# A change to a kernel

A Trainium2 kernel in Tile for eight cores. Each change is traced through the code before it is run; then its result is given, and at the end why.

## The inputs

From the reference program:

~~~python
kernel_name = 'mk_adaln_d1_jaxref_r8_61d2ea'
~~~

The reference program's inputs, by name, type and shape, before any split over the cores:

~~~text
L0_attn_x: bfloat16 [4, 512, 128]
L0_attn_Wd_q_w: bfloat16 [128, 64]
L0_attn_Wd_q_b: bfloat16 [64]
L0_attn_Wu_q_w: bfloat16 [64, 128]
L0_attn_Wu_q_b: bfloat16 [128]
L0_attn_Wq_r_w: bfloat16 [64, 128]
L0_attn_Wq_r_b: bfloat16 [128]
L0_attn_Wk_r_w: bfloat16 [128, 128]
L0_attn_Wk_r_b: bfloat16 [128]
L0_attn_Wd_kv_w: bfloat16 [128, 64]
L0_attn_Wd_kv_b: bfloat16 [64]
L0_attn_Wu_k_w: bfloat16 [64, 128]
L0_attn_Wu_k_b: bfloat16 [128]
L0_attn_Wu_v_w: bfloat16 [64, 128]
L0_attn_Wu_v_b: bfloat16 [128]
L0_attn_Wo_w: bfloat16 [128, 128]
L0_attn_Wo_b: bfloat16 [128]
L0_ffn_Wg: bfloat16 [128, 8]
L0_ffn_W1: bfloat16 [8, 128, 512]
L0_ffn_b1: bfloat16 [8, 512]
L0_ffn_W2: bfloat16 [8, 512, 128]
L0_ffn_b2: bfloat16 [8, 128]
L0_c: bfloat16 [4, 128]
L0_wmod: bfloat16 [128, 768]
~~~

## The kernel

This version passes the check below.

~~~python
from contextlib import ExitStack
import numpy as np
import concourse.bass as bass
from concourse import mybir
from concourse.libnrt import PhysicalAddress, get_dma_mask_from_physical, logical_to_physical_core_id
F32, BF, F16, I32 = mybir.dt.float32, mybir.dt.bfloat16, mybir.dt.float16, mybir.dt.int32
ALU = mybir.AluOpType
ACT = mybir.ActivationFunctionType
AX = mybir.AxisListType
GROUP = [list(range(8))]
D, S, NQ, H, HD, E, FF = 128, 512, 256, 16, 8, 8, 512
TOPK = 512
NT = 64
SLACK = 0.125
SAFE = 80.0
FOLDED = (1, 3, 5, 7)
WARM1, WARM2 = 10, 0
def input_shard_spec():
    return {"L0_attn_x": (("core_a", "core_b"), None, None), "L0_c": (("core_a", "core_b"), None)}
def _consts():
    import ml_dtypes
    p = np.arange(128)
    hb = (p[:, None] // 8 == p[None, :] // 8).astype(float)
    oz = np.zeros((128, 4, 32))
    for r in range(4):
        oz[:, r, 8 * r : 8 * r + 8] = 1
    drop = np.eye(128) - (p[:, None] == 127)
    c16 = np.concatenate([hb, oz.reshape(128, 128), drop], 1).astype(np.float16)
    rmask = ((p[:, None] // 8) % 4 == np.arange(4)[None]).astype(np.float32)
    hmask = (p[:, None] // 8 == np.arange(16)[None]).astype(np.float32)
    c32 = np.concatenate([rmask, hmask], 1).astype(np.float32)
    pos = np.arange(S, dtype=np.float32)
    ang = pos * np.float32(1.0 / 64)
    cs, sn = np.cos(ang), np.sin(ang)
    rope = np.stack([cs - 1, cs - 1, -sn, sn])
    rope = rope.astype(np.float32)
    rope = np.ascontiguousarray(rope.reshape(4, 2, 128, 2).transpose(0, 1, 3, 2)).reshape(4, S)
    sel = np.zeros((4, 32))
    sel[0, 0] = sel[1, 1] = sel[2, 0] = sel[3, 1] = 1
    iota = np.repeat(np.arange(1, NT + 1)[:, None], 8, 1).reshape(1, -1)
    iota = np.broadcast_to(iota, (128, NT * 8)).astype(ml_dtypes.bfloat16)
    return c16, c32, rope, sel.astype(np.float16), iota
def kernel(tc, ins, outs):
    nc = tc.nc
    pe, act, dve, pool, sp = nc.tensor, nc.scalar, nc.vector, nc.gpsimd, nc.sync
    A = {k[len("L0_") :]: v for k, v in ins.items()}
    out = outs[0]
    c16_h, c32_h, rope_h, sel_h, iota_h = _consts()
    c16_d = nc.inline_tensor(c16_h, name="k_c16")
    c32_d = nc.inline_tensor(c32_h, name="k_c32")
    rope_d = nc.inline_tensor(rope_h, name="k_rope")
    sel_d = nc.inline_tensor(sel_h, name="k_sel")
    iota_d = nc.inline_tensor(iota_h, name="k_iota")
    row = lambda ap: ap[:].rearrange("(o n) -> o n", o=1)
    with ExitStack() as es:
        sb = es.enter_context(tc.sbuf_pool(name="sb", bufs=1))
        def T(shape, dt, name):
            return sb.tile(shape, dt, name=name)
        region = ExitStack()
        region.enter_context(tc.manual_schedule())
        col = lambda ap: ap[:].rearrange("(n o) -> n o", o=1)
        xt = T([128, 4, 128], BF, "xt")
        sp.dma_start(out=xt[:].rearrange("p (h n) d -> p h n d", h=2), in_=A["attn_x"][0].rearrange("(h p n) d -> p h n d", p=128, n=2))
        act.preload_act_table_set("natural_log_exp_and_others")
        wmod = T([128, 768], BF, "wmod")
        act.dma_start(out=wmod[:], in_=A["wmod"][:, :])
        wq2 = T([64, 2, 128], BF, "wq2")
        act.dma_start(out=wq2[:, 1, :], in_=A["attn_Wu_q_w"][:, :])
        ident = T([128, 128], F16, "ident")
        pool.memset(ident[:], 0.0)
        pool.affine_select(out=ident[:], in_=ident[:], pattern=[[-1, 128]], compare_op=ALU.not_equal, fill=1.0, base=0, channel_multiplier=1)
        ccol = T([128, 1], BF, "ccol")
        bdc = T([128, 1], BF, "bdc")
        bcol = T([128, 4], BF, "bcol")
        with nc.allow_non_contiguous_dma(reason="single columns"):
            pool.dma_start(out=ccol[:], in_=A["c"][:, :].rearrange("o d -> d o"))
            pool.dma_start(out=bdc[0:64, :], in_=col(A["attn_Wd_q_b"]))
            for i, k in enumerate(("Wq_r_b", "Wu_q_b", "Wu_v_b", "Wk_r_b")):
                pool.dma_start(out=bcol[:, i : i + 1], in_=col(A["attn_" + k]))
                if i == 1:
                    pool.dma_start(out=bdc[64:128, :], in_=col(A["attn_Wd_kv_b"]))
        b1x = T([128, 3, FF], BF, "b1x")
        last = T([1, 128], F16, "last")
        ones16 = T([128, 128], F16, "ones16")
        dve.memset(ones16[:], 1.0)
        eps = T([128, 1], F32, "eps")
        dve.memset(eps[:], 1e-5)
        onesb = T([128, 256], BF, "onesb")
        dve.memset(onesb[:], 1.0)
        brw = T([128, 3, 128], BF, "brw")
        dve.memset(brw[:, 0, :], 1.0078125 / TOPK / NT)
        dve.memset(brw[:, 1, :], -1.359375 / 2048 / NT)
        dve.memset(brw[:, 2, :], 1.359375 / 2048)
        dve.memset(b1x[:], 0.0)
        wd = T([128, 128], BF, "wd")
        sp.dma_start(out=wd[:, 0:64], in_=A["attn_Wd_q_w"][:, :])
        sp.dma_start(out=wd[:, 64:128], in_=A["attn_Wd_kv_w"][:, :])
        wkv = T([128, 2, 128], BF, "wkv")
        sp.dma_start(out=wkv[64:128, 0, :], in_=A["attn_Wu_k_w"][:, :])
        wkr = T([128, 128], BF, "wkr")
        sp.dma_start(out=wkr[:], in_=A["attn_Wk_r_w"][:, :])
        sp.dma_start(out=wq2[:, 0, :], in_=A["attn_Wq_r_w"][:, :])
        sp.dma_start(out=wkv[64:128, 1, :], in_=A["attn_Wu_v_w"][:, :])
        c32 = T([128, 20], F32, "c32")
        sp.dma_start(out=c32[:], in_=c32_d[:, :])
        rmask, hmask = c32[:, 0:4], c32[:, 4:20]
        c16 = T([128, 384], F16, "c16")
        sp.dma_start(out=c16[:], in_=c16_d[:, :])
        hb, oz, drop = c16[:, 0:128], c16[:, 128:256], c16[:, 256:384]
        rope = T([4, S], F32, "rope")
        sp.dma_start(out=rope[:], in_=rope_d[:, :])
        sel = T([4, 32], F16, "sel")
        sp.dma_start(out=sel[:], in_=sel_d[:, :])
        wo = T([128, 128], BF, "wo")
        sp.dma_start(out=wo[:], in_=A["attn_Wo_w"][:, :])
        bo = T([1, 128], BF, "bo")
        sp.dma_start(out=bo[:], in_=row(A["attn_Wo_b"]))
        w1 = T([128, E, FF], BF, "w1")
        w2 = T([128, E, 4, 128], BF, "w2")
        b1e = T([1, FF], BF, "b1e")
        sp.dma_start(out=b1e[:], in_=A["ffn_b1"][7:8, :])
        sp.dma_start(out=b1x[127:128], in_=A["ffn_b1"][1:6:2, :].rearrange("(o e) f -> o e f", o=1))
        b1r = T([32, 128], BF, "b1r")
        sp.dma_start(out=b1r[:], in_=A["ffn_b1"][:, :].rearrange("e (c f) -> (e c) f", f=128))
        for i in range(2):
            e = slice(4 * i, 4 * i + 4)
            sp.dma_start(out=w1[:, e, :], in_=A["ffn_W1"][e].rearrange("e d f -> d e f"))
        for i in range(2):
            e = slice(4 * i, 4 * i + 4)
            sp.dma_start(out=w2[:, e], in_=A["ffn_W2"][e].rearrange("e (c p) h -> p e c h", p=128))
        wg = T([128, E], BF, "wg")
        sp.dma_start(out=wg[:], in_=A["ffn_Wg"][:, :])
        b2 = T([E, 128], BF, "b2")
        sp.dma_start(out=b2[:], in_=A["ffn_b2"][:, :])
        iota = T([128, NT, 8], BF, "iota")
        sp.dma_start(out=iota[:].rearrange("p a b -> p (a b)"), in_=iota_d[:, :])
        pid_pool = nc.gpsimd.partition_id()
        off_pool = nc.gpsimd.snap((pid_pool % 2) * NQ)
        nhalf_pool = nc.gpsimd.snap((pid_pool % 2) * 2)
        xof = T([128, 2, 128], F32, "xof")
        hr = T([128, NQ], F16, "hr")
        w1x = T([128, E, FF], F16, "w1x")
        mx1 = T([128, 128], F16, "mx1")
        vz = T([128, 4, H, 32], F16, "vz")
        KT = T([128, S], F16, "KT")
        QM = T([128, 4, NQ], F16, "QM")
        KT0 = T([32, S], F16, "KT0")
        QM0 = T([32, NQ], F16, "QM0")
        modc = T([128, 4], F32, "modc")
        gab = T([128, 2, 128], F16, "gab")
        wog = T([128, 128], F16, "wog")
        bog = T([1, 128], F16, "bog")
        b2g = T([128, 128], F16, "b2g")
        w2g = T([128, E, 4, 128], F16, "w2g")
        b1c = T([128, 32], F32, "b1c")
        flag = T([1, 1], I32, "flag")
        attnT = T([128, NQ], F16, "attnT")
        MM = dict(skip_group_check=True)
        bq = T([128, 1], F32, "bq")
        gr = T([128, 256], F32, "gr")
        bvc = T([128, 1], F16, "bvc")
        zbs = T([128, 1], F16, "zbs")
        sa16 = T([128, 1], F16, "sa16")
        zk = T([128, 4], F16, "zk")
        z4 = T([128, 4], F16, "z4")
        ropeq = T([4, NQ], F32, "ropeq")
        scc = T([128, 128], F16, "scc")
        hT = T([128, S], F16, "hT")
        wkc = T([128, 128], F16, "wkc")
        wqc = T([128, 132], F16, "wqc")
        wvc = T([128, 128], F16, "wvc")
        sq = T([128, S + NQ], BF, "sq")
        og = T([128, 8, 256], BF, "og")
        qf = T([128, NQ], F16, "qf")
        attn = ExitStack()
        pA = attn.enter_context(tc.psum_pool(name="pA", bufs=1))
        nd = pA.tile([128, 512], F32, name="nd")
        aux = pA.tile([128, 512], F32, name="aux")
        num, den = nd[:, 0:NQ], nd[:, NQ : 2 * NQ]
        pools = {}
        ppool = attn.enter_context(tc.sbuf_pool(name="pp", bufs=5))
        SC = lambda g: (pools["p1"] if g % 2 else pA).tile([128, 1536], F32, name="sc")
        units = [(4 * j + r, half) for r in (1, 2, 3, 0) for half in range(2) for j in (1, 2, 3, 0)]
        groups = [units[i : i + 3] for i in range(0, len(units), 3)]
        first = set()
        def scores(g, fill=512):
            us, sc = groups[g], SC(g)
            if fill:
                pe.matmul(sc[:, 0:fill], lhsT=ident[:], rhs=hT[:, 0:fill], start=True, stop=True, **MM)
            for t in range(2):
                for i, (h, half) in enumerate(us):
                    j, r = h // 4, h % 4
                    kt = 2 * half + t
                    kk, qq = (KT[32 * j : 32 * j + 32], QM[32 * j : 32 * j + 32, r, :]) if h else (KT0, QM0[:])
                    pe.matmul(sc[:, 512 * i + 256 * t : 512 * i + 256 * t + 256], lhsT=kk[:, 128 * kt : 128 * kt + 128], rhs=qq, start=True, stop=True, tile_position=(32 * j, 0), **MM)
            return sc
        pts, pss = {}, {}
        def exps(g, sc):
            w = 512 * len(groups[g])
            pt = ppool.tile([128, 1536], BF, name="pt")
            act.activation(pt[:, 0:w], sc[:, 0:w], ACT.Exp, scale=1.0 / 12)
            pts[g] = pt
        def sums(g):
            n = len(groups[g])
            ps = ppool.tile([128, 3, NQ], BF, name="ps")
            pv = pts[g][:, 0 : 512 * n].rearrange("p (i t q) -> p i t q", i=n, t=2)
            dve.tensor_tensor(ps[:, 0:n, :], pv[:, :, 0, :], pv[:, :, 1, :], ALU.add)
            pss[g] = ps
        def values(b, part):
            for k, which in (((0, 0), (1, 0)), ((0, 1),))[part]:
                for u in range(4 * b, 4 * b + 4):
                    (h, half), (g, i) = units[u], divmod(u, 3)
                    j, r = h // 4, h % 4
                    kt = 2 * half + k
                    st_ = j not in first
                    first.add(j)
                    lhsT, rhs, dst = (vz[:, kt, h, :], pts[g][:, 512 * i + 256 * k : 512 * i + 256 * k + 256], num) if which == 0 else (oz[:, 32 * r : 32 * r + 32], pss[g][:, i, :], den)
                    pe.matmul(dst[32 * j : 32 * j + 32, :], lhsT=lhsT, rhs=rhs, start=st_, stop=b == 7, tile_position=(0, 32 * j), **MM)
        with tc.psum_pool(name="p0", bufs=1) as p0:
            pid_pe = nc.tensor.partition_id()
            off_pe = nc.tensor.snap((pid_pe % 2) * NQ)
            B = [p0.tile([128, 512], F32, name=f"B{i}") for i in range(3)]
            wdp, wqp, wkp, wvp = B[0][:, 0:128], B[0][:, 256:388], aux[:, 256:384], B[0][:, 0:128]
            modp, bqp, zbp, bvp = B[1][:, 0:4], B[1][:, 8:9], B[1][:, 9:10], B[0][:, 400:401]
            htp = [nd[:, 0:256], B[2][:, 0:256]]
            ktp, qtp, vp = [B[2][:, 0:256], nd[:, 0:256]], aux[:, 0:256], aux
            pe.matmul(B[0][:, 401:402], lhsT=ident[:], rhs=ident[:, 0:1], start=True, stop=True, **MM)
            dum0 = SC(0)
            def keep(n):
                for _ in range(n):
                    pe.matmul(dum0[:, 0:256], lhsT=ident[:], rhs=onesb[:], start=True, stop=True, **MM)
            keep(10)
            sce = T([128, 1], F32, "sce")
            act.activation(sce[:], ccol[:], ACT.Exp, scale=-1.0)
            st = T([128, 4, 6], F32, "st")
            mv = T([128, 4, 2], F32, "mv")
            scr = T([128, 1], F32, "scr")
            ccf = T([128, 1], F32, "ccf")
            scf = T([128, 1], F32, "scf")
            sc1 = T([128, 1], F16, "sc1")
            agg = lambda n: dve.bn_aggr(mv[:, n, :], st[:, n, :])
            dve.bn_stats(st[:, 0, :], xt[:, 0, :])
            dve.bn_stats(st[:, 1, :], xt[:, 1, :])
            agg(0)
            dve.bn_stats(st[:, 2, :], xt[:, 2, :])
            agg(1)
            dve.bn_stats(st[:, 3, :], xt[:, 3, :])
            agg(2)
            dve.tensor_copy(ccf[:], ccol[:])
            agg(3)
            dve.tensor_scalar(sce[:], sce[:], 1.0, None, ALU.add)
            pe.matmul(wdp, lhsT=wd[:], rhs=ident[:], start=True, stop=True, **MM)
            keep(2)
            wdT = T([128, 128], F16, "wdT")
            lnv = T([128, 4], F32, "lnv")
            act.activation(lnv[:], mv[:, :, 1], ACT.Ln, bias=eps[:], scale=1.0)
            rs = T([128, 4], F32, "rs")
            act.activation(rs[:], lnv[:], ACT.Exp, scale=-0.5)
            act.activation(wdT[:], wdp, ACT.Copy)
            dve.reciprocal(scr[:], sce[:])
            dve.tensor_scalar(scf[:], ccf[:], scr[:], None, ALU.mult)
            dve.tensor_copy(sc1[:], scf[:])
            act.activation(scc[:], ones16[:], ACT.Copy, scale=scf[:])
            xn = T([128, 4, 128], F16, "xn")
            def norm(n):
                dve.tensor_scalar(xn[:, n, :], xt[:, n, :], mv[:, n, 0:1], rs[:, n : n + 1], ALU.subtract, ALU.mult)
                pe.matmul(htp[n // 2][:, 128 * (n % 2) : 128 * (n % 2) + 128], lhsT=xn[:, n, :], rhs=ident[:], start=True, stop=True, **MM)
            for i, j in enumerate((0, 1, 3, 4)):
                pe.matmul(modp[:, i : i + 1], lhsT=wmod[:, 128 * j : 128 * j + 128], rhs=sc1[:], start=True, stop=i % 2 == 0, **MM)
                if i % 2:
                    pe.matmul(modp[:, i : i + 1], lhsT=ident[:], rhs=ones16[:, 0:1], start=False, stop=True, **MM)
            norm(2)
            norm(3)
            keep(2)
            dve.tensor_copy(modc[:], modp)
            pe.matmul(wkp, lhsT=wdT[64:128, :], rhs=wkv[64:128, 0, :], start=True, stop=False, **MM)
            pe.matmul(wkp, lhsT=ident[:], rhs=wkr[:], start=False, stop=True, **MM)
            norm(0)
            norm(1)
            for i in range(2):
                pe.matmul(wqp[:, 0:128], lhsT=wdT[0:64, :], rhs=wq2[:, i, :], start=i == 0, stop=i == 1, **MM)
            for o, c in ((128, slice(0, 2)), (130, slice(1, 2)), (131, slice(0, 1))):
                pe.matmul(wqp[:, o : o + c.stop - c.start], lhsT=wdT[0:64, :], rhs=wq2[:, 0, c], start=True, stop=True, **MM)
            act.activation(hT[:, 256:512], htp[1], ACT.Copy, scale=modc[:, 1:2])
            act.activation(wkc[:], wkp, ACT.Copy)
            act.activation(wqc[:], wqp, ACT.Copy)
            dve.tensor_copy(sa16[:], modc[:, 0:1])
            dve.tensor_scalar(hT[:, 0:256], htp[0], modc[:, 1:2], None, ALU.mult)
            pool.memset(vz[:], 0.0)
            pool.tensor_copy(xof[:], xt[:, bass.ds(nhalf_pool, 2), :])
            for z, w in ((zk, wkr), (z4, ident)):
                pool.tensor_copy(z[:, 0:2], w[:, 0:2])
                pool.tensor_copy(z[:, 2:3], w[:, 1:2])
                pool.tensor_copy(z[:, 3:4], w[:, 0:1])
            pool.tensor_copy(ropeq[:], rope[:, bass.ds(off_pool, NQ)])
            qown = hT[:, bass.ds(off_pe, NQ)]
            for i in range(2):
                pe.matmul(bqp, lhsT=wq2[:, i, :], rhs=bdc[0:64, :], start=i == 0, stop=False, **MM)
            pe.matmul(zbp, lhsT=wq2[:, 0, :], rhs=bdc[0:64, :], start=False, stop=False, **MM)
            for i in range(2):
                pe.matmul(bqp, lhsT=ident[:], rhs=bcol[:, i : i + 1], start=False, stop=False, **MM)
            pe.matmul(zbp, lhsT=ident[:], rhs=bcol[:, 0:1], start=False, stop=True, **MM)
            pe.matmul(ktp[1], lhsT=wkc[:], rhs=hT[:, 256:512], start=True, stop=True, **MM)
            pe.matmul(ktp[0], lhsT=wkc[:], rhs=hT[:, 0:256], start=True, stop=True, **MM)
            pe.matmul(bqp, lhsT=wqc[:, 0:128], rhs=sa16[:], start=False, stop=True, **MM)
            pe.matmul(qtp, lhsT=wqc[:, 0:128], rhs=qown, start=True, stop=True, **MM)
            pe.matmul(wvp, lhsT=wdT[64:128, :], rhs=wkv[64:128, 1, :], start=True, stop=True, **MM)
            keep(4)
            dve.tensor_copy(bq[:], bqp)
            act.activation(KT[:, 0:256], ktp[0], ACT.Copy)
            act.activation(KT[:, 256:512], ktp[1], ACT.Copy)
            dve.tensor_copy(zbs[:], zbp)
            dve.tensor_scalar(QM[:, 1, :], qtp, bq[:], rmask[:, 1:2], ALU.add, ALU.mult)
            act.activation(wvc[:], wvp, ACT.Copy)
            sc0 = scores(0, 0)
            exps(0, sc0)
            pe.matmul(bvp, lhsT=wkv[64:128, 1, :], rhs=bdc[64:128, :], start=True, stop=False, **MM)
            pe.matmul(bvp, lhsT=ident[:], rhs=bcol[:, 2:3], start=False, stop=False, **MM)
            pe.matmul(bvp, lhsT=wvc[:], rhs=sa16[:], start=False, stop=True, **MM)
            dve.tensor_scalar(qf[:], qtp, bq[:], None, ALU.add)
            dve.tensor_copy(bvc[:], bvp)
            for r in (2, 3, 0):
                pool.tensor_scalar(QM[:, r, :], qf[:], rmask[:, r : r + 1], None, ALU.mult)
        with attn, tc.psum_pool(name="p1", bufs=1) as p1:
            pools["p1"] = p1
            scs = [sc0, scores(1)]
            for i, j in enumerate((2, 5)):
                pe.matmul(nd[:, 128 * i : 128 * i + 128], lhsT=scc[:], rhs=wmod[:, 128 * j : 128 * j + 128], start=True, stop=True, **MM)
            dve.tensor_copy(gr[:], nd[:, 0:256])
            for n in range(4):
                pe.matmul(vp[:, 128 * n : 128 * n + 128], lhsT=hT[:, 128 * n : 128 * n + 128], rhs=wvc[:], start=True, stop=True, **MM)
            for n in range(4):
                vzn = vz[:, n].rearrange("p h m -> p (h m)")
                vzv = bass.AP(vzn.tensor, vzn.offset, [list(vzn.ap[0]), [128, 4], [40, 4], [1, 8]])
                dve.tensor_copy(vzv, vp[:, 128 * n : 128 * n + 128].rearrange("p (j r d) -> p j r d", j=4, r=4))
            zt = T([4, S + NQ], F16, "zt")
            zb = T([4, 2], F32, "zb")
            nm = T([128, 2], F32, "nm")
            bad = T([128, 1], BF, "bad")
            bof = T([1, 128], F32, "bof")
            gm = T([128, 256], F32, "gm")
            gs = T([128, 256], F32, "gs")
            def rope_zk():
                for i, (w, z) in enumerate(((wqc[:, 128:132], zbs[:]), (zk[:], bcol[:, 3:4]))):
                    pe.matmul(nd[0:4, i : i + 1], lhsT=z4[:], rhs=z, start=True, stop=False, **MM)
                    pe.matmul(nd[0:4, i : i + 1], lhsT=w, rhs=sa16[:], start=False, stop=True, **MM)
                pe.matmul(aux[0:4, :], lhsT=zk[:], rhs=hT[:], start=True, stop=True, **MM)
                dve.tensor_copy(zb[:], nd[0:4, 0:2])
                dve.scalar_tensor_tensor(zt[:, 0:S], aux[0:4, :], zb[:, 1:2], rope[:], ALU.add, ALU.mult)
            def rope_zq():
                pe.matmul(aux[0:4, 0:NQ], lhsT=wqc[:, 128:132], rhs=qown, start=True, stop=True, **MM)
                dve.scalar_tensor_tensor(zt[:, S:], aux[0:4, 0:NQ], zb[:, 0:1], ropeq[:], ALU.add, ALU.mult)
            def rope_k():
                pe.matmul(aux[0:32, :], lhsT=sel[:], rhs=zt[:, 0:S], start=True, stop=True, **MM)
                dve.tensor_tensor(KT0[:], aux[0:32, :], KT[0:32, :], ALU.add)
            def rope_q():
                pe.matmul(aux[0:32, 0:NQ], lhsT=sel[:], rhs=zt[:, S:], start=True, stop=True, **MM)
                pe.matmul(aux[0:1, 256:384], lhsT=bvc[:], rhs=wo[:], start=True, stop=True, **MM)
                pe.matmul(aux[:, 384:416], lhsT=b1r[:], rhs=ident[0:32, 0:32], start=True, stop=True, **MM)
                dve.tensor_tensor(QM0[:], aux[0:32, 0:NQ], QM[0:32, 0, :], ALU.add)
                dve.tensor_tensor(bof[:], aux[0:1, 256:384], bo[:], ALU.add)
                dve.tensor_copy(b1c[:], aux[:, 384:416])
            def fold_wo():
                pool.tensor_tensor(wog[:], wo[:], gab[:, 0, :], ALU.mult)
                pool.tensor_tensor(bog[:], bof[:], gab[0:1, 0, :], ALU.mult)
            def squares():
                pool.tensor_tensor(sq[:, 0:S], KT[:], KT[:], ALU.mult)
                pool.tensor_tensor(sq[:, S:], qf[:], qf[:], ALU.mult)
            def squares0k():
                pool.tensor_tensor(sq[0:8, 0:S], KT0[0:8, :], KT0[0:8, :], ALU.mult)
            def squares0q():
                pool.tensor_tensor(sq[0:8, S:], QM0[0:8, :], QM0[0:8, :], ALU.mult)
            def norm_k():
                pe.matmul(aux[:], lhsT=hb, rhs=sq[:, 0:S], start=True, stop=True, **MM)
                dve.reduce_max(nm[:, 0:1], aux[:], axis=AX.X)
            def norm_q():
                pe.matmul(aux[:, 0:NQ], lhsT=hb, rhs=sq[:, S:], start=True, stop=True, **MM)
                dve.reduce_max(nm[:, 1:2], aux[:, 0:NQ], axis=AX.X)
                dve.tensor_scalar(bad[:], nm[:, 0:1], nm[:, 1:2], float((12 * SAFE) ** 2), ALU.mult, ALU.is_ge)
            def guard():
                pe.matmul(aux[:, 0:1], lhsT=ones16[:], rhs=bad[:], start=True, stop=True, **MM)
                dve.tensor_copy(flag[:], aux[0:1, 0:1])
            def gates():
                pool.tensor_scalar(gs[:], gr[:], 0.0, 2.0, ALU.is_ge, ALU.mult)
                pool.tensor_scalar(gs[:], gs[:], -1.0, None, ALU.add)
                pool.tensor_tensor(gm[:], gs[:], gr[:], ALU.mult)
                pool.tensor_scalar(gm[:], gm[:], 0.25, None, ALU.max)
                pool.tensor_tensor(gab[:].rearrange("p a b -> p (a b)"), gs[:], gm[:], ALU.mult)
            def zero_og():
                pool.memset(og[:], 0.0)
            def fold_w2(e):
                pool.tensor_tensor(w2g[:, e], w2[:, e], gab[:, 1:2, :].to_broadcast([128, 4, 128]), ALU.mult)
            def fold_b2():
                pool.memset(b2g[:], 0.0)
                pool.tensor_tensor(b2g[0:E, :], b2[:], gab[0:E, 1, :], ALU.mult)
            def mod_w1():
                pool.memset(hr[:], 1.0)
                pool.memset(last[:], 0.0)
                pool.memset(last[:, 127:128], 1.0)
                pool.tensor_scalar(mx1[:, 0:127], drop[:, 0:127], modc[:, 3:4], None, ALU.mult)
                pool.tensor_copy(mx1[:, 127:128], modc[:, 2:3])
            def fold_w1(i, dst=aux[:]):
                pe.matmul(dst, lhsT=mx1[:], rhs=w1[:, FOLDED[i], :], start=True, stop=i < 3, **MM)
                if i < 2:
                    dve.tensor_tensor(w1x[:, FOLDED[i], :], dst, b1x[:, i, :], ALU.add)
            def fold_w1_last():
                for i in (2, 3):
                    fold_w1(i, wx[:, 512 * i - 1024 : 512 * i - 512])
                pe.matmul(wx[:, 512:1024], lhsT=last[:], rhs=b1e[:], start=False, stop=True, **MM)
            w1f = [lambda i=i: fold_w1(i) for i in range(2)]
            w2f = [lambda e=e: fold_w2(e) for e in range(E)]
            extra = [[mod_w1, squares, gates], [rope_zk], [rope_zq], [rope_k, squares0k], [rope_q, squares0q, fold_wo], [w1f[0], w2f[0], w2f[1], zero_og], [w1f[1]], [norm_k], [norm_q], [guard, fold_b2, w2f[2], w2f[3], w2f[4]], [w2f[5], w2f[6], w2f[7]]]
            after = {2: 0, 3: 1, 4: 2, 6: 3, 7: 4, 8: 5, 10: 6}
            pend = []
            fill = [512, 320, 320, 192, 0, 128, 128, 128, 320]
            for g, us in enumerate(groups):
                if g:
                    exps(g, scs[g])
                    sums(g - 1)
                while pend:
                    values(pend.pop(), 1)
                if g in after:
                    values(after[g], 0)
                    pend.append(after[g])
                for f in extra[g]:
                    f()
                if g + 2 < len(groups):
                    scs.append(scores(g + 2, fill[g]))
            wx = SC(1)
            fold_w1_last()
            fl = nc.values_load(flag[0:1, 0:1], min_val=0, max_val=256)
            values(6, 1)
            sums(10)
            act.activation(w1x[:, FOLDED[3], :], wx[:, 512:1024], ACT.Copy)
            values(7, 0)
            values(7, 1)
            dve.tensor_tensor(w1x[:, FOLDED[2], :], wx[:, 0:512], b1x[:, 2, :], ALU.add)
            with tc.If(fl > 0):
                with tc.sbuf_pool(name="sp3", bufs=1) as s3:
                    ps = SC(1)
                    sps, sc3, num3, den3 = ps[:, 0:512], ps[:, 512:768], ps[:, 1024:1280], ps[:, 1280:1536]
                    dve.tensor_copy(KT[0:8, :], KT0[0:8, :])
                    dve.tensor_copy(QM[0:32, 0, :], QM0[:])
                    qall = s3.tile([128, NQ], F16, name="qall")
                    dve.tensor_tensor(qall[:], QM[:, 0, :], QM[:, 1, :], ALU.add)
                    dve.tensor_tensor(qall[:], qall[:], QM[:, 2, :], ALU.add)
                    dve.tensor_tensor(qall[:], qall[:], QM[:, 3, :], ALU.add)
                    vt = s3.tile([128, 4, 128], F16, name="vt")
                    for n in range(4):
                        vzn = vz[:, n].rearrange("p h m -> p (h m)")
                        vzv = bass.AP(vzn.tensor, vzn.offset, [list(vzn.ap[0]), [128, 4], [40, 4], [1, 8]])
                        dve.tensor_copy(vt[:, n, :].rearrange("p (j r d) -> p j r d", j=4, r=4), vzv)
                    hcol = s3.tile([128, 1], F32, name="hcol")
                    mx = s3.tile([128, 2], F32, name="mx")
                    mh = s3.tile([128, 2, 128], BF, name="mh")
                    qh = s3.tile([128, NQ], F16, name="qh")
                    pt3 = s3.tile([128, NQ], BF, name="pt3")
                    rd3 = s3.tile([128, NQ], F32, name="rd3")
                    acc3 = s3.tile([128, NQ], F32, name="acc3")
                    dve.memset(acc3[:], 0.0)
                    with tc.For_i(0, H, 1) as h:
                        dve.tensor_copy(hcol[:], hmask[:, bass.ds(h, 1)])
                        dve.tensor_scalar(qh[:], qall[:], hcol[:], None, ALU.mult)
                        for qt in range(2):
                            pe.matmul(sps, lhsT=qh[:, 128 * qt : 128 * qt + 128], rhs=KT[:], start=True, stop=True, **MM)
                            dve.reduce_max(mx[:, qt : qt + 1], sps, axis=AX.X)
                            dve.tensor_scalar(mh[:, qt, :], ident[:], mx[:, qt : qt + 1], -1.0, ALU.mult, ALU.mult)
                        for kt in range(4):
                            for qt in range(2):
                                q = slice(128 * qt, 128 * qt + 128)
                                pe.matmul(sc3[:, q], lhsT=KT[:, 128 * kt : 128 * kt + 128], rhs=qh[:, q], start=True, stop=False, **MM)
                                pe.matmul(sc3[:, q], lhsT=ones16[:], rhs=mh[:, qt, :], start=False, stop=True, **MM)
                            act.activation(pt3[:], sc3, ACT.Exp, scale=1.0 / 12)
                            pe.matmul(num3, lhsT=vt[:, kt, :], rhs=pt3[:], start=kt == 0, stop=kt == 3, **MM)
                            pe.matmul(den3, lhsT=ones16[:], rhs=pt3[:], start=False, stop=kt == 3, **MM)
                        dve.reciprocal(rd3[:], den3)
                        dve.scalar_tensor_tensor(rd3[:], num3, hcol[:], rd3[:], ALU.mult, ALU.mult)
                        dve.tensor_tensor(acc3[:], acc3[:], rd3[:], ALU.add)
                    dve.tensor_copy(num, acc3[:])
                    dve.memset(den, 1.0)
            dum = SC(0)
            def warm(n, dst=dum):
                for _ in range(n):
                    pe.matmul(dst[:, 0:256], lhsT=ident[:], rhs=hT[:, 0:256], start=True, stop=True, **MM)
            x1p = aux[:, 0:NQ]
            for n in range(2):
                pe.matmul(x1p[:, 128 * n : 128 * n + 128], lhsT=onesb[0:1, 0:128], rhs=bog[:], start=n == 0, stop=False, **MM)
            warm(5)
            dens = T([128, NQ], F32, "dens")
            for n in range(2):
                q = slice(128 * n, 128 * n + 128)
                act.activation(dens[:, q], den[:, q], ACT.Ln)
            for n in range(2):
                q = slice(128 * n, 128 * n + 128)
                act.activation(dens[:, q], dens[:, q], ACT.Exp, scale=-1.0)
                dve.tensor_tensor(attnT[:, q], num[:, q], dens[:, q], ALU.mult)
            for n in range(2):
                q = slice(128 * n, 128 * n + 128)
                pe.matmul(x1p[:, q], lhsT=attnT[:, q], rhs=wog[:], start=False, stop=True, **MM)
            x1 = T([128, 2, 128], F32, "x1")
            dve.tensor_tensor(x1[:].rearrange("p n d -> p (n d)"), x1p, xof[:].rearrange("p n d -> p (n d)"), ALU.add)
            warm(WARM1)
        with tc.psum_pool(name="p4", bufs=1) as p4:
            HP = lambda shape, dt=F32: p4.tile(shape, dt, name="hp", bufs=3)
            MS = lambda shape: p4.tile(shape, F32, name="ms", bufs=1)
            ypb = [p4.tile([128, 512], F32, name=f"yp{i}") for i in range(4)]
            yp = lambda e, n: ypb[(0, 0, 1, 1, 3, 2, 0, 1)[e]][:, 256 * (e in (1, 3)) + 128 * n : 256 * (e in (1, 3)) + 128 * n + 128]
            st2 = T([128, 2, 6], F32, "st2")
            mv2 = T([128, 2, 2], F32, "mv2")
            for n in range(2):
                dve.bn_stats(st2[:, n, :], x1[:, n, :])
            for n in range(2):
                dve.bn_aggr(mv2[:, n, :], st2[:, n, :])
            ln2 = T([128, 2], F32, "ln2")
            act.activation(ln2[:], mv2[:, :, 1], ACT.Ln, bias=eps[:], scale=1.0)
            rs2 = T([128, 2], F32, "rs2")
            act.activation(rs2[:], ln2[:], ACT.Exp, scale=-0.5)
            act.preload_act_table_set("gelu_and_others")
            xn2 = T([128, 2, 128], F16, "xn2")
            h2 = T([128, NQ], F16, "h2")
            wm = MS([128, 256])
            warm(WARM2, wm)
            h2p = [HP([128, 128]) for _ in range(2)]
            lgp = HP([128, 2, E])
            for n in range(2):
                dve.tensor_scalar(xn2[:, n, :], x1[:, n, :], mv2[:, n, 0:1], rs2[:, n : n + 1], ALU.subtract, ALU.mult)
                pe.matmul(h2p[n][:], lhsT=xn2[:, n, :], rhs=ident[:], start=True, stop=True, **MM)
            warm(2, wm)
            for n in range(2):
                q = slice(128 * n, 128 * n + 128)
                dve.tensor_scalar(h2[:, q], h2p[n][:], modc[:, 3:4], modc[:, 2:3], ALU.mult, ALU.add)
                act.activation(hr[0:127, q], h2p[n][0:127, :], ACT.Copy)
                pe.matmul(lgp[:, n, :], lhsT=h2[:, q], rhs=wg[:], start=True, stop=True, **MM)
            lg = T([128, E, 2], F32, "lg")
            dve.tensor_copy(lg[:], lgp[:].rearrange("p n e -> p e n"))
            lx = T([128, 8, 2], F32, "lx")
            with tc.collective(replica_groups=GROUP, shared_outs=[lx[:]], sems=1) as cc:
                (recv,) = cc.sems
                cc.remote_dma_broadcast_einops(lx[:], lg[:], remote_sem=recv, rearrange="R p S n -> S p R n")
                cc.wait_inc(recv, 16, acquire=[lx[:]])
            gt = T([128, E, 2], F32, "gt")
            mk = T([128, 8, 2], F32, "mk")
            msk = T([128, 8, 2], F32, "msk")
            rr = [T([128, 16], F32, f"rr{i}") for i in range(3)]
            db = [T([128, 16], BF, f"db{i}") for i in range(3)]
            nn = [T([128, 1], F32, f"nn{i}") for i in range(3)]
            lxf = lx[:].rearrange("p r n -> p (r n)")
            def bracket():
                pn = T([128, 2], BF, "pn")
                scrap = T([128, 16], F32, "scrap")
                dve.tensor_scalar(scrap[:], lxf, 1e-20, 0.0, ALU.max, ALU.add, accum_out=pn[:, 0:1])
                dve.tensor_scalar(scrap[:], lxf, 0.0, 0.0, ALU.min, ALU.add, accum_out=pn[:, 1:2])
                br = MS([128, 2])
                pe.matmul(br[:, 0:1], lhsT=brw[:, 0, :], rhs=pn[:, 0:1], start=True, stop=False, **MM)
                pe.matmul(br[:, 0:1], lhsT=brw[:, 1, :], rhs=pn[:, 1:2], start=False, stop=True, **MM)
                pe.matmul(br[:, 1:2], lhsT=brw[:, 2, :], rhs=pn[:, 1:2], start=True, stop=True, **MM)
                rw = T([128, 1], F32, "rw")
                dve.reciprocal(rw[:], br[:, 0:1])
                lo = T([128, 1], F32, "lo")
                dve.tensor_scalar(db[0][:], lxf, br[:, 1:2], rw[:], ALU.subtract, ALU.mult)
                dve.tensor_copy(lo[:], br[:, 1:2])
                return lambda: dve.tensor_scalar(rr[0][:], lxf, lo[:], rw[:], ALU.subtract, ALU.mult)
            def search(it, *hooks):
                cnt = MS([128, NT])
                for v0 in (0, 8):
                    ind = T([128, NT, 8], BF, f"ind{v0}")
                    dve.tensor_tensor(ind[:], db[it][:, v0 : v0 + 8].unsqueeze(1).to_broadcast([128, NT, 8]), iota[:], ALU.is_ge)
                    for v in range(8):
                        pe.matmul(cnt[:], lhsT=ones16[:], rhs=ind[:, :, v], start=(v0 + v == 0), stop=(v0 + v == 15), **MM)
                for f in hooks:
                    f()
                junk = T([128, NT], F32, "junk")
                off = -SLACK if it < 2 else 0.0
                dve.tensor_scalar(junk[:], cnt[:], float(TOPK) - 0.5, off, ALU.is_ge, ALU.add, accum_out=nn[it][:])
                if it < 2:
                    s = NT / (1.0 + SLACK)
                    dve.tensor_scalar(db[it + 1][:], rr[it][:], nn[it][:], s, ALU.subtract, ALU.mult)
                else:
                    dve.tensor_scalar(msk[:].rearrange("p r n -> p (r n)"), db[2][:], nn[2][:], None, ALU.is_ge)
            def refine(it):
                s = NT / (1.0 + SLACK)
                dve.tensor_scalar(rr[it + 1][:], rr[it][:], nn[it][:], s, ALU.subtract, ALU.mult)
            def gate_act():
                act.activation(gt[:], lg[:], ACT.Tanh, scale=0.5)
            def gate_dve():
                dve.tensor_scalar(gt[:], gt[:], 0.5, 0.5, ALU.mult, ALU.add)
            hids = {}
            def w1mm(k):
                e, c2 = k // 2, k % 2
                if c2 == 0:
                    hids[e] = hpool.tile([128, 4, NQ], BF, name="hid")
                hp = HP([128, 2, NQ])
                fold = e in FOLDED
                for t in range(2):
                    c = 2 * c2 + t
                    pe.matmul(hp[:, t, :], lhsT=(w1x if fold else w1)[:, e, 128 * c : 128 * c + 128], rhs=hr[:] if fold else h2[:], start=True, stop=True, **MM)
                if fold:
                    act.activation(hids[e][:, 2 * c2 : 2 * c2 + 2, :], hp[:], ACT.Gelu)
                else:
                    for t in range(2):
                        c = 2 * c2 + t
                        act.activation(hids[e][:, c, :], hp[:, t, :], ACT.Gelu, bias=b1c[:, 4 * e + c : 4 * e + c + 1])
            def w2mm(e):
                for n in range(2):
                    for c in range(4):
                        pe.matmul(yp(e, n), lhsT=hids[e][:, c, 128 * n : 128 * n + 128], rhs=w2g[:, e, c, :], start=(n == 0 and c == 0 and e not in (1, 3)), stop=c == 3, **MM)
            acc = T([128, 2, 128], F32, "acc")
            ob = T([128, 2, 128], BF, "ob")
            wt = T([128, E, 2], F32, "wt")
            wt16 = T([128, 2, 128], F16, "wt16")
            pool.memset(wt16[:], 0.0)
            wtT = T([128, NQ], F16, "wtT")
            def exchange():
                with tc.collective(replica_groups=GROUP, shared_outs=[mk[:]], sems=1) as cc:
                    (recv,) = cc.sems
                    cc.remote_dma_broadcast_einops(mk[:], msk[:], remote_sem=recv, rearrange="R p S n -> S p R n")
                    cc.wait_inc(recv, 16, acquire=[mk[:]])
            def selected():
                early(1)
                dve.tensor_tensor(wt[:], mk[:], gt[:], ALU.mult)
                pool.tensor_copy(wt16[:, :, 0:E], wt[:].rearrange("p e n -> p n e"))
            def combine(e):
                for n in range(2):
                    dve.scalar_tensor_tensor(acc[:, n, :], yp(e, n), wt[:, e, n : n + 1], x1[:, n, :] if e == 5 else acc[:, n, :], ALU.mult, ALU.add)
            ye = [T([128, 512], F16, f"ye{i}") for i in range(3)]
            dg = [T([128, 128], F16, f"dg{i}") for i in range(10)]
            def early(i):
                if i == 0:
                    act.activation(ye[i][:], ypb[i][:], ACT.Copy)
                elif i == 1:
                    dve.tensor_copy(ye[i][:], ypb[i][:])
                else:
                    dve.tensor_copy(ye[2][:, 0:256], ypb[3][:, 0:256])
            def weights():
                for i in range(10):
                    e, n = i // 2, i % 2
                    (dve if i < 7 else pool).tensor_scalar(dg[i][:], ident[:], wt[:, e, n : n + 1], None, ALU.mult)
                early(2)
            fb = {}
            def bias2a():
                fb["a"] = bp = MS([128, 512])
                for n in range(2):
                    pe.matmul(bp[:, 256 + 128 * n : 384 + 128 * n], lhsT=wt16[:, n, :], rhs=ident[:], start=n == 0, stop=True, **MM)
                act.activation(wtT[:], bp[:, 256:512], ACT.Copy)
            def bias2b():
                bp = MS([128, 512])
                for n in range(2):
                    o = bp[:, 128 * n : 128 * n + 128]
                    for e in range(5):
                        pe.matmul(o, lhsT=dg[2 * e + n][:], rhs=ye[e // 2][:, 256 * (e % 2) + 128 * n : 256 * (e % 2) + 128 * n + 128], start=n == 0 and e == 0, stop=False, **MM)
                    pe.matmul(o, lhsT=wtT[:, 128 * n : 128 * n + 128], rhs=b2g[:], start=False, stop=True, **MM)
                for n in range(2):
                    dve.tensor_tensor(ob[:, n, :], acc[:, n, :], bp[:, 128 * n : 128 * n + 128], ALU.add)
            hpool = es.enter_context(tc.sbuf_pool(name="hp", bufs=3))
            fin = {}
            pre = {6: [gate_act], 8: [lambda: early(0)], 12: [selected, weights]}
            mid = {
                3: [lambda: fin.update(rr0=bracket())],
                5: [lambda: search(0, lambda: fin["rr0"]())],
                7: [lambda: search(1, lambda: refine(0))],
                9: [lambda: search(2, lambda: refine(1), gate_dve)],
                11: [exchange],
                15: [bias2a],
            }
            w1mm(0)
            w1mm(1)
            w1mm(2)
            for k in range(3, 16):
                for f in pre.get(k, []):
                    f()
                w1mm(k)
                for f in mid.get(k, []):
                    f()
                if k % 2 == 1:
                    w2mm((k - 3) // 2)
            combine(5)
            combine(6)
            w2mm(7)
            combine(7)
            bias2b()
            dst = out[:, :, :].rearrange("b s d -> (b s) d").rearrange("(r p n) d -> p r (n d)", p=128, n=2)
            sp.dma_start(out=dst[:, 0, :], in_=ob[:].rearrange("p n d -> p (n d)"))
            hv = [slice(0, 64), slice(64, 128)]
            with tc.collective(replica_groups=GROUP, shared_outs=[og[:]], sems=2) as cc:
                for arm in tc.SwitchCoreId([mybir.EngineType.Pool], n=128):
                    rank, me = arm.logical % 8, arm.pa.phys
                    phys = [logical_to_physical_core_id(arm.logical - rank + r, arm.node_id_4) for r in range(8)]
                    if rank:
                        root = PhysicalAddress.from_phys(phys[0], node_id=arm.node_id_4)
                        for recv, h in zip(cc.sems, hv):
                            cc.remote_dma(og[h, rank, :], ob[h].rearrange("p n d -> p (n d)"), remote_sem=recv, pid=root.pnc, routing_id=root.rid, dma_engine_mask=get_dma_mask_from_physical(me, phys[0]))
                    else:
                        cc.wait_entry_barrier(synchronizes=[og[:]])
                        for recv, h in zip(cc.sems, hv):
                            cc.wait_inc(recv, sum(bin(get_dma_mask_from_physical(p, me)).count("1") for p in phys[1:]), acquire=[og[h]])
            for h in hv:
                sp.dma_start(out=dst[h, 1:8, :], in_=og[h, 1:8, :])
        region.close()
~~~

## The check

Each version is built for the chip and then run in the instruction-level simulator with its race detector on. The run must end, and the outputs must be finite and agree with the reference within bounds. A version can fail by a data race, a semaphore race, a deadlock, NaN or inf, wrong values, a read of memory that it has not written, or a refusal by the build. The simulator fills memory that was never written with NaN and refuses most reads of bytes that still belong to an earlier tile. Tile gives a tile its slot at its first write; tiles of one tag take their slots in the order in which the code first writes them, while other ready work may be reordered; a deadlock over slots is found when the kernel is built.

## Change 1, to the kernel above

~~~diff
--- before.py
+++ after.py
@@ -14,7 +14,7 @@
 SLACK = 0.125
 SAFE = 80.0
 FOLDED = (1, 3, 5, 7)
-WARM1, WARM2 = 10, 0
+WARM1, WARM2 = 13, 0
 def input_shard_spec():
     return {"L0_attn_x": (("core_a", "core_b"), None, None), "L0_c": (("core_a", "core_b"), None)}
 def _consts():
@@ -79,7 +79,7 @@
                 pool.dma_start(out=bcol[:, i : i + 1], in_=col(A["attn_" + k]))
                 if i == 1:
                     pool.dma_start(out=bdc[64:128, :], in_=col(A["attn_Wd_kv_b"]))
-        b1x = T([128, 3, FF], BF, "b1x")
+        b1x = T([128, 4, FF], BF, "b1x")
         last = T([1, 128], F16, "last")
         ones16 = T([128, 128], F16, "ones16")
         dve.memset(ones16[:], 1.0)
@@ -119,7 +119,8 @@
         w2 = T([128, E, 4, 128], BF, "w2")
         b1e = T([1, FF], BF, "b1e")
         sp.dma_start(out=b1e[:], in_=A["ffn_b1"][7:8, :])
-        sp.dma_start(out=b1x[127:128], in_=A["ffn_b1"][1:6:2, :].rearrange("(o e) f -> o e f", o=1))
+        sp.dma_start(out=b1x[127:128, 0:3], in_=A["ffn_b1"][1:6:2, :].rearrange("(o e) f -> o e f", o=1))
+        sp.dma_start(out=b1x[127:128, 3], in_=A["ffn_b1"][0:1, :])
         b1r = T([32, 128], BF, "b1r")
         sp.dma_start(out=b1r[:], in_=A["ffn_b1"][:, :].rearrange("e (c f) -> (e c) f", f=128))
         for i in range(2):
@@ -434,7 +435,6 @@
             act.activation(w1x[:, FOLDED[3], :], wx[:, 512:1024], ACT.Copy)
             values(7, 0)
             values(7, 1)
-            dve.tensor_tensor(w1x[:, FOLDED[2], :], wx[:, 0:512], b1x[:, 2, :], ALU.add)
             with tc.If(fl > 0):
                 with tc.sbuf_pool(name="sp3", bufs=1) as s3:
                     ps = SC(1)
@@ -482,6 +482,7 @@
             def warm(n, dst=dum):
                 for _ in range(n):
                     pe.matmul(dst[:, 0:256], lhsT=ident[:], rhs=hT[:, 0:256], start=True, stop=True, **MM)
+            dve.tensor_tensor(w1x[:, FOLDED[2], :], wx[:, 0:512], b1x[:, 2, :], ALU.add)
             x1p = aux[:, 0:NQ]
             for n in range(2):
                 pe.matmul(x1p[:, 128 * n : 128 * n + 128], lhsT=onesb[0:1, 0:128], rhs=bog[:], start=n == 0, stop=False, **MM)
@@ -590,11 +591,13 @@
                 if c2 == 0:
                     hids[e] = hpool.tile([128, 4, NQ], BF, name="hid")
                 hp = HP([128, 2, NQ])
-                fold = e in FOLDED
+                fold, bm = e in FOLDED, e == 0
                 for t in range(2):
                     c = 2 * c2 + t
-                    pe.matmul(hp[:, t, :], lhsT=(w1x if fold else w1)[:, e, 128 * c : 128 * c + 128], rhs=hr[:] if fold else h2[:], start=True, stop=True, **MM)
-                if fold:
+                    if bm:
+                        pe.matmul(hp[:, t, :], lhsT=b1x[:, 3, 128 * c : 128 * c + 128], rhs=onesb[:], start=True, stop=False, **MM)
+                    pe.matmul(hp[:, t, :], lhsT=(w1x if fold else w1)[:, e, 128 * c : 128 * c + 128], rhs=hr[:] if fold else h2[:], start=not bm, stop=True, **MM)
+                if fold or bm:
                     act.activation(hids[e][:, 2 * c2 : 2 * c2 + 2, :], hp[:], ACT.Gelu)
                 else:
                     for t in range(2):
~~~

### Trace

1. The diff in order.
 - `WARM1` goes from 10 to 13: three more matmuls from `warm(WARM1)` into `dum`.
 - `b1x` grows from `[128, 3, FF]` to `[128, 4, FF]` BF, from 3072 to 4096 bytes per partition.
 - The `b1x` load is split: slots 0 to 2 of partition 127 from rows 1, 3, 5, and slot 3 from row 0 of `ffn_b1`.
 - The DVE add that makes `w1x[:, FOLDED[2], :]` from `wx[:, 0:512]` moves from before `tc.If(fl > 0)` to after it, past `dum = SC(0)` and `def warm`. It touches tag `sc` of pool `p1`.
 - `w1mm` gets `bm = e == 0`: a bias matmul from `b1x[:, 3, ...]` and `onesb` precedes the main matmul, and one Gelu covers both halves.

2. `WARM1`. `dum = SC(0)` takes tag `sc` in `pA`, whose previous tile is group 10's scores (g = 10 is even). Its last reader, `exps(10, scs[10])`, lies before the If. Each warm matmul writes columns 0:256 with `start=True`, and nothing reads them. Three more change only time.

3. `b1x` contents. `dve.memset(b1x[:], 0.0)` covers all four slots, and both DMAs come later in the code on the same tile, so Tile orders them after the memset. The destination `b1x[127:128, 0:3]` is [1, 3, 512] against a source of rows 1, 3, 5 as [1, 3, 512]. The destination `b1x[127:128, 3]` is [1, 512] against `A["ffn_b1"][0:1, :]`, also [1, 512]. Both are BF, as the original load was, so no cast arises. Slot 3 therefore holds row 0 in partition 127 and zeros elsewhere. The old reads of `b1x[:, i, :]` for i = 0, 1, 2 keep their meaning. Growth is 1 KiB per partition, too small to warrant a sum.

4. `w1mm` for e = 0, k = 0: c2 = 0 and `hp` is [128, 2, 256] F32, 2048 bytes, one bank. For t = 0 the bias matmul has `start=True`: lhsT is [128, 128] BF, rhs is `onesb` [128, 256] BF, and the output is `b1[0, c*128 + m]` in every column. The main matmul has `start=not bm`, which is False, so it adds.

5. Does t = 1's `start=True` spoil the t = 0 half? The Trainium skill's PSUM page says that such a matmul clears written-bits over the whole bank on its quadrants and leaves data alone. At that point both matmuls of t = 0 are complete in issue order, and no later accumulation targets columns 0:256. For t = 1 the bias overwrites columns 256:512 and sets the bits, and the main matmul adds. k = 1 repeats this with c = 2, 3. Both halves hold a finished sum when the Gelu reads them.

6. The Gelu for e = 0 takes `hp[:]` [128, 2, 256] into `hids[0][:, 2*c2:2*c2+2, :]`, the folded experts' form. The bias was `b1c[:, 0 + c]` and now lies inside the sum. For e = 2 (k = 4), `bm` is False, so `start=not bm` is True and the per-t activations with `b1c` remain. For e = 7 (k = 15), `fold` is True and `start` is True, unchanged. Values agree.

7. The moved add: who holds its source? `wx = SC(1)` is a tile of tag `sc` in `pools["p1"]`. It is written by `fold_w1_last()`: i = 2 to `wx[:, 0:512]`, i = 3 to `wx[:, 512:1024]`, then the `last` matmul. Its readers are the ACT copy of `wx[:, 512:1024]`, still before the If, and the DVE add of `wx[:, 0:512]`, now after the If.

8. Is there another tile of that tag between? Inside the If: `ps = SC(1)`, so g % 2 = 1 selects `p1` again, with name `sc` and shape [128, 1536] F32. `p1` opens with `bufs=1`, so the tag has one slot of 6144 bytes, three banks. PSUM is otherwise filled: `nd` 1 bank, `aux` 1, `sc` of `pA` 3, `sc` of `p1` 3, total 8. No spare slot exists.

9. Is `ps` truly written inside the If? `sps = ps[:, 0:512]`, and `pe.matmul(sps, lhsT=qh[...], rhs=KT[:], ...)` in the `For_i` writes it, followed by writes to `sc3`, `num3` and `den3`. The first write to `ps` needs the slot, and the slot is freed only after every accessor of `wx`.

10. Order before the change: the DVE add stood ahead of `tc.If`, so all readers of `wx` preceded the first write of `ps`, and the slot passed on. After the change the last reader of `wx` follows the whole If block. The matmul into `sps` waits for the release of `wx`; that release waits for the add; and the add stands after the If.

11. Can the add be hoisted ahead of the If to break the cycle? The code runs under `tc.manual_schedule()`, entered at the top and closed at `region.close()`, so the written order is kept. The If is also scheduled as one unit, so the add cannot be interleaved into it. DVE would pass the block first, and inside it `dve.reduce_max(mx[...], sps, ...)` needs the very matmul that lacks its slot. The cycle is closed.

12. Could the branch simply not be taken at run time? `fl` may be 0, but slots are assigned when the kernel is built, with the If body included. The unmet request for the slot of `ps` arises whatever `flag` holds.

13. Remaining places. `w1x[:, 5, :]` is first read by `w1mm(10)`, well after the moved add. `p1` closes after `warm(WARM1)`, so `p4` tiles follow the read. The add reads PSUM for one input and SBUF for the other, which is legal on DVE. `onesb` is not rewritten before `w1mm`.

14. Weighing: the bias matmul, the `b1x` split and the warm count close cleanly. The moved read keeps `wx` alive across `ps = SC(1)` in a one-slot tag, and that is a certain circular wait over the slot on every schedule. The forecast is a slot deadlock found during the build, before any value is computed.

Verdict before the run: it deadlocks (chance of passing: 7 in 100).

### Result

The version deadlocked.

~~~text
concourse.bass_interp.DeadlockException: Deadlock detected!
Tile sc_660 (needed by I-656, BassTileConditionalBlock from kernel.py::438) is waiting for a slot of tag 'sc' (without tag= or offset=, a tile's tag is its name) of pool 'p1' (bufs=1); all of that tag's slots are held by sc_619.
If the tiles on a line above must be live at the same time, raise bufs= for their tag or give some of them another tag.
Core 0, ins I-735, InstTensorTensor from kernel.py::485 deadlocked waiting for instruction I-656, BassTileConditionalBlock from kernel.py::438 to start in instruction I-735
Core 0, ins I-736, InstMatmult from kernel.py::488 deadlocked waiting for instruction I-656, BassTileConditionalBlock from kernel.py::438 to start in instruction I-736
Core 0, ins I-737, InstMatmult from kernel.py::488 deadlocked waiting for instruction I-736, InstMatmult from kernel.py::488 to start in instruction I-737
Core 0, ins I-738, InstMatmult from kernel.py::484 deadlocked waiting for instruction I-737, InstMatmult from kernel.py::488 to start in instruction I-738
Core 0, ins I-739, InstMatmult from kernel.py::484 deadlocked waiting for instruction I-738, InstMatmult from kernel.py::484 to start in instruction I-739
Core 0, ins I-740, InstMatmult from kernel.py::484 deadlocked waiting for instruction I-739, InstMatmult from kernel.py::484 to start in instruction I-740
Core 0, ins I-744, InstActivation from kernel.py::493 deadlocked waiting for instruction I-732, InstMemset from kernel.py::480 to complete in instruction I-744
Core 0, ins I-744, InstActivation from kernel.py::493 deadlocked waiting for instruction I-731, InstTensorCopy from /op
~~~

## Trying a fix

Steps 8 to 12 found this fault. In the message, sc_660 is `ps` inside the block I-656, and sc_619 is `wx`, holder of the single slot of tag `sc` in `p1`; I-735 is the moved add, waiting for I-656. A repair has to put the last read of `wx` ahead of `tc.If(fl > 0)` again.

~~~diff
--- before.py
+++ after.py
@@ -436,4 +436,5 @@
             values(7, 0)
             values(7, 1)
+            dve.tensor_tensor(w1x[:, FOLDED[2], :], wx[:, 0:512], b1x[:, 2, :], ALU.add)
             with tc.If(fl > 0):
                 with tc.sbuf_pool(name="sp3", bufs=1) as s3:
@@ -483,5 +484,4 @@
                 for _ in range(n):
                     pe.matmul(dst[:, 0:256], lhsT=ident[:], rhs=hT[:, 0:256], start=True, stop=True, **MM)
-            dve.tensor_tensor(w1x[:, FOLDED[2], :], wx[:, 0:512], b1x[:, 2, :], ALU.add)
             x1p = aux[:, 0:NQ]
             for n in range(2):
~~~

With the add before the If, both readers of `wx` precede the first write of `ps`, so the slot passes on as in the passing version. What remains is the bias matmul of expert 0, the fourth slot of `b1x` and three more warm matmuls. The extra 1 KiB per partition and the bf16 bias row next to a main matmul in the same bank are the only new risks; shapes and start flags fit, so a pass is likely. Chance of passing: 92 in 100.

The patched version passed the check.

The pass confirms that with the add before the If the slot of `wx` frees in time; the patched version was not run on a chip. The patch cures the fault for the check and gives up the moved read. "A repair has to put the last read of `wx` ahead" is false: `ps = SC(0)` would also part the tiles, since the last reader of that slot, `exps(10, scs[10])`, precedes the If.

## Why change 1 failed

The rule, from the message and from the description of the check: a tile gets its slot at its first write, and it cannot get one while every slot of its tag is held by a tile with an access still to come. A conditional block is ordered as one unit, and in the message the moved add I-735 waits for the block I-656 to start, so here a read written after the block cannot release a slot that the block needs. In the passing kernel both readers of `wx` stood before the block, which freed the slot in time.

On a chip. The build stops while the instructions are being ordered, so no program exists and nothing reaches a chip.

The trace in hindsight. The forecast was right. Steps 7, 8, 9 and 12 decided it together with the order in steps 10 and 11, and steps 7, 8, 9 and 12 hold. Steps 10 and 11 place the wait at the matmul into `sps`, with DVE already at the block; the message places it at the whole block I-656, which never starts. The cycle is the same. The bank count of step 8 recounts to 1 + 1 + 3 + 3 = 8, and 1536 F32 values are 6144 bytes. Step 11 rested on `tc.manual_schedule()` keeping the written order, whose definition is not printed; the message bears the order out for the moved add and the block. The patched version keeps the `b1x` split, the bias matmul for e = 0 and the three added warm matmuls, so the check accepts what steps 2 to 6 closed. Nothing printed shows whether the check executes the If body.

To carry over. When a read of a tile is moved past a conditional block, check whether any tile first written inside that block shares its tag and pool, and whether `bufs` leaves a slot for it. The block is ordered as one unit, so the read cannot slip into it; where the read is also held behind the block, as here, the slot never frees.
